# A change to a kernel

A Trainium2 kernel in Tile. Each change is traced through the code before it is run; then its result is given, and at the end why.

## The inputs

From the reference program:

~~~python
kernel_name = 'mk_perceiver_d1_seqx_r4_2cb2ee'
~~~

The reference program's inputs, by name, type and shape:

~~~text
x: float32 [16, 64, 1024]
ctx_4096: float32 [16, 1024, 1024]
L0_xattn_Wq: float32 [1024, 1024]
L0_xattn_Wk: float32 [1024, 256]
L0_xattn_Wv: float32 [1024, 256]
L0_xattn_Wo: float32 [1024, 1024]
L0_attn_wq: float32 [1024, 1024]
L0_attn_bq: float32 [1024]
L0_attn_wk: float32 [1024, 256]
L0_attn_bk: float32 [256]
L0_attn_wv: float32 [1024, 256]
L0_attn_bv: float32 [256]
L0_ffn_w_gate: float32 [2752, 1024]
L0_ffn_w_up: float32 [2752, 1024]
L0_ffn_w_down: float32 [1024, 2752]
L0_ffn_s_gate: float32 [1]
L0_ffn_s_up: float32 [1]
L0_ffn_s_down: float32 [1]
~~~

## The kernel

This version passes the check below.

~~~python
import math
from contextlib import ExitStack
import numpy as np
import concourse.bass as bass
import concourse.tile as tile
from concourse import bass_isa, mybir
from concourse.masks import make_identity
from concourse._compat import with_exitstack
F32 = mybir.dt.float32
BF = mybir.dt.bfloat16
F8 = mybir.dt.float8e4
AF = mybir.ActivationFunctionType
ALU = mybir.AluOpType
AX = mybir.AxisListType
PSUM = bass.MemoryType.PSUM
DRAM = bass.MemoryType.DRAM
P = 128
DIM = 1024
B = 16
NQ = 64
NK = 1024
NT = B * NQ // P
KC = DIM // P
HD = 32
KVD = 256
INTER = 2752
NCH = 8
CW = INTER // NCH
NIC = (INTER + P - 1) // P
LAST = INTER - (NIC - 1) * P
NW = INTER * DIM
EPS = 1e-5
SCALE = HD ** -0.5
SQRT7 = math.sqrt(7.0)
MAGIC = 12582912.0
ARENA = 201.125
@with_exitstack
def kernel_body(
    ctx: ExitStack,
    tc: tile.TileContext,
    x: bass.AP,
    ctxT: bass.AP,
    wq: bass.AP,
    wkv: bass.AP,
    wo: bass.AP,
    wq2: bass.AP,
    wkv2: bass.AP,
    bq: bass.AP,
    bk: bass.AP,
    bv: bass.AP,
    wg: bass.AP,
    wu: bass.AP,
    wd: bass.AP,
    sg: bass.AP,
    su: bass.AP,
    sd: bass.AP,
    rope: bass.AP,
    out: bass.AP,
):
    nc = tc.nc
    const = ctx.enter_context(tc.tile_pool(name="const", bufs=1))
    small = ctx.enter_context(tc.tile_pool(name="small", bufs=6))
    arenap = ctx.enter_context(tc.tile_pool(name="arena", bufs=1))
    ps_t = ctx.enter_context(tc.tile_pool(name="ps_t", bufs=1, space=PSUM))
    ps_m = ctx.enter_context(tc.tile_pool(name="ps_m", bufs=2, space=PSUM))
    ps_w_closed = ExitStack()
    ps_w = ps_w_closed.enter_context(tc.tile_pool(name="ps_w", bufs=1, space=PSUM))
    turns = [0]
    def t_tile(shape, dtype, name, n=None):
        turns[0] ^= 1
        n = turns[0] if n is None else n
        return ps_t.tile(shape, dtype, tag=f"t{n}", name=name)
    def m_tile(name):
        return ps_m.tile([P, 512], F32, tag="m", name=name)
    arena = arenap.tile([P, int(ARENA * 256)], F32, name="arena")
    def place(kb, shape, dtype=F32):
        first, n = round(kb * 256), math.prod(shape) * mybir.dt.size(dtype)
        a = arena[:, first : first + (n + 3) // 4]
        if dtype != F32:
            a = a.bitcast(dtype)
        a = a[:, : math.prod(shape)]
        if len(shape) > 1:
            names = [f"a{i}" for i in range(len(shape))]
            sizes = dict(zip(names[1:], shape[1:]))
            a = a.rearrange(f"p ({' '.join(names)}) -> p {' '.join(names)}", **sizes)
        return a
    class Ring:
        def __init__(self, *kbs):
            self.kbs, self.n = kbs, 0
        def next(self, shape, dtype=F32):
            kb = self.kbs[self.n % len(self.kbs)]
            self.n += 1
            return place(kb, shape, dtype)
    ident = const.tile([P, P], F32, name="ident")
    make_identity(nc, ident)
    ident_b = const.tile([P, P], BF, name="ident_b")
    neg_half = const.tile([P, 1], F32, name="neg_half")
    nc.gpsimd.memset(neg_half, -0.5)
    ones = const.tile([P, HD], F32, name="ones")
    nc.vector.memset(ones, 1.0)
    pick = const.tile([P, 2, HD], F32, name="pick")
    nc.vector.memset(pick, 0.0)
    for g in range(2):
        nc.vector.memset(pick[:, g, g : g + 1], 1.0)
    minus = const.tile([P, P], BF, name="minus")
    nc.vector.memset(minus, -1.0)
    bq_sb = const.tile([P, 8], F32, name="bq_sb")
    bk_sb = const.tile([P, 2], F32, name="bk_sb")
    asum = const.tile([P, 3, 2 * NCH], F32, name="asum")
    tot = const.tile([P, 3], F32, name="tot")
    wmean = const.tile([P, 3], F32, name="wmean")
    inverse = const.tile([P, 3], F32, name="inverse")
    magic = const.tile([P, 2], F32, name="magic")
    for i, c in enumerate((MAGIC, -MAGIC)):
        nc.vector.memset(magic[:, i : i + 1], c)
    wscale = const.tile([P, 3], F32, name="wscale")
    beta = const.tile([P, NT], F32, name="beta")
    cgate = const.tile([P, NT], F32, name="cgate")
    cup = const.tile([P, NT], F32, name="cup")
    dram = ctx.enter_context(tc.tile_pool(name="dram", bufs=1, space=DRAM))
    ternary = [
        [dram.tile([P, INTER], F8, name=f"ternary{m}_{c}") for c in range(NCH)] for m in range(2)
    ]
    ternary_d = dram.tile([NCH, P, INTER], F8, name="ternary2")
    ternary.append([ternary_d[c] for c in range(NCH)])
    tops = [dram.tile([1, 1024], F32, name=f"tops{i}") for i in range(2)]
    def layernorm(dst, src, name):
        made = []
        return [
            lambda: made.append(layernorm_scale(src, name)),
            lambda: nc.vector.tensor_scalar(
                dst, src, made[0][0][:, 0:1], made[0][1], ALU.subtract, ALU.mult
            ),
        ]
    def layernorm_scale(src, name):
        stats = small.tile([P, 2, 6], F32, tag="stats", name=f"st_{name}")
        for i in range(2):
            nc.vector.bn_stats(stats[:, i, :], src[:, bass.ts(i, 512)])
        mv = small.tile([P, 2], F32, tag="mv", name=f"mv_{name}")
        nc.vector.bn_aggr(mv, stats.rearrange("p a b -> p (a b)"))
        ve = small.tile([P, 1], F32, tag="ve", name=f"ve_{name}")
        nc.vector.tensor_scalar_add(ve, mv[:, 1:2], EPS)
        rstd = small.tile([P, 1], F32, tag="rstd", name=f"rs_{name}")
        nc.gpsimd.tensor_tensor(rstd, ve, neg_half, ALU.pow)
        return mv, rstd
    qa = [place(16 * g, [B * 4 * NQ]) for g in range(2)]
    queries = [a.rearrange("p (b r q) -> p b r q", r=4, q=NQ) for a in qa]
    outputs = [a.rearrange("p (t r b q) -> p t r b q", r=4, b=2, q=NQ) for a in qa]
    kv_ring = Ring(32, 40, 48, 56)
    stream = Ring(64, 80)
    x1 = [place(112 + 4 * t, [DIM]) for t in range(NT)]
    xs = [place(kb, [DIM]) for kb in (96, 100, 104, 108, 184, 188, 128, 132)]
    p_ring = Ring(*range(112, 168, 8))
    acc = place(168, [4, 256])
    shift_by = place(176, [1024])
    most = place(180, [1024])
    ws_ring, ternary_at = Ring(184, 195.75), 190.71875
    rs = place(192.25, [256])
    aside = [place(193.25 + g, [256]) for g in range(2)]
    blocks = place(176, [1024])
    turned_top = place(195.25, [HD])
    quarters = most[:, 0:P].rearrange("p (i q) -> p i q", i=4)
    def load_x(dst, t):
        nc.sync.dma_start(dst, x[bass.ts(t, P), :])
    def load(src):
        st = stream.next([KC, 512])
        nc.sync.dma_start(st, src)
        return st
    def load_queries(st, src, engine, pieces):
        n = 4 // pieces
        for i in range(pieces):
            engine.dma_start(st[:, i * n : (i + 1) * n], src[:, i * n : (i + 1) * n])
        return st
    def matmul_steps(out, lhsT, rhs, done):
        made = []
        def piece(first):
            if first:
                made.append(out())
            for k in range(0, 4) if first else range(4, KC):
                nc.tensor.matmul(
                    made[0], lhsT=lhsT(k), rhs=rhs(k), start=(k == 0), stop=(k == KC - 1)
                )
            if not first:
                done(made[0])
        return [lambda: piece(True), lambda: piece(False)]
    wkvs = place(96, [KC, 512])
    first = stream.next([KC, 512])
    for k in range(KC):
        nc.sync.dma_start(first[:, k, :], ctxT[0, 0, :, k, :])
        nc.scalar.dma_start(wkvs[:, k, :], wkv[:, k, :])
    nc.scalar.copy(ident_b, ident)
    for t in range(NT // 2):
        load_x(x1[t], t)
    wqs = [load_queries(place(144, [4, KC, P]), wq[0], nc.sync, 2)]
    second = load(ctxT[0, 1])
    wqs.append(load_queries(place(160, [4, KC, P]), wq[1], nc.sync, 1))
    for t in range(NT // 2, NT):
        load_x(x1[t], t)
    for i, s in enumerate((sg, su, sd)):
        nc.sync.dma_start(wscale[:, i : i + 1], s.to_broadcast([P, 1]))
    nc.sync.dma_start(bq_sb, bq)
    nc.sync.dma_start(bk_sb, bk)
    def transposed(dst, xn, name, tile, engines):
        for i in range(2):
            tp = tile(f"{name}_{i}")
            tp = tp.rearrange("p (k q) -> p k q", k=4)
            for k in range(4):
                nc.tensor.transpose(tp[:, k, :], xn[:, bass.ts(i * 4 + k, P)], ident)
            if engines[i] == "act":
                nc.scalar.copy(dst[i], tp)
            else:
                nc.vector.tensor_copy(dst[i], tp)
    def tt_tile(name):
        return t_tile([P, 512], F32, name)
    n1T = [[place(kb + 8 * i, [4, 512]) for i in range(2)] for kb in (48, 64)]
    n1s = x1
    def transpose1(t):
        cols = bass.ts(t % 4, P)
        dst = [a[:, :, cols] for a in n1T[t // 4]]
        transposed(dst, n1s[t], f"n1p_{t}", tt_tile, ("act", "act"))
    def query(half, g, r, xT):
        dst = queries[g][:, half * 8 : half * 8 + 8, r, :]
        return matmul_steps(
            lambda: m_tile(f"q_{half}_{g}_{r}"),
            lambda k: wqs[g][:, r, k, :],
            lambda k: xT[k // 4][:, k % 4, :],
            lambda ps: nc.scalar.mul(dst, ps.rearrange("p (b q) -> p b q", q=NQ), SCALE),
        )
    ctx_halves = {(0, 0): first, (0, 1): second}
    def load_context(b, h):
        ctx_halves[b, h] = load(ctxT[b, h])
    def project(b):
        kT = kv_ring.next([2, NK])
        v = kv_ring.next([8, KVD])
        key_steps, value_steps = [], []
        def keys(h, g):
            return matmul_steps(
                lambda: m_tile(f"k_{b}_{h}_{g}"),
                lambda k: wkvs[:, k, bass.ts(g, P)],
                lambda k: ctx_halves[b, h][:, k, :],
                lambda ps: nc.scalar.copy(kT[:, g, bass.ts(h, 512)], ps),
            )
        def values(h, kt):
            ps = m_tile(f"v_{b}_{h}_{kt}")
            for k in range(KC):
                nc.tensor.matmul(
                    ps[:, :KVD],
                    lhsT=ctx_halves[b, h][:, k, bass.ts(kt, P)],
                    rhs=wkvs[:, k, KVD:],
                    start=(k == 0),
                    stop=(k == KC - 1),
                )
            nc.scalar.copy(v[:, h * 4 + kt, :], ps[:, :KVD])
        for h in range(2):
            key_steps.append(keys(h, 0) + keys(h, 1))
            value_steps.append([lambda h=h, kt=kt: values(h, kt) for kt in range(4)])
        return kT, v, key_steps, value_steps
    def project_first(kT, v):
        keys = [m_tile(f"k_first_{g}") for g in range(2)]
        vs = [ps_w.tile([P, 2, 2, 256], F32, tag=f"w{h}", name=f"v_first_{h}") for h in range(2)]
        for k in range(KC):
            for g in range(2):
                nc.tensor.matmul(
                    keys[g],
                    lhsT=wkvs[:, k, bass.ts(g, P)],
                    rhs=first[:, k, :],
                    start=(k == 0),
                    stop=(k == KC - 1),
                )
            for kt in range(4):
                nc.tensor.matmul(
                    vs[kt // 2][:, kt % 2, 0, :],
                    lhsT=first[:, k, bass.ts(kt, P)],
                    rhs=wkvs[:, k, KVD:],
                    start=(k == 0),
                    stop=(k == KC - 1),
                )
        for g in range(2):
            nc.scalar.copy(kT[:, g, 0:512], keys[g])
        for h in range(2):
            nc.scalar.copy(v[:, 2 * h : 2 * h + 2, :], vs[h][:, :, 0, :])
    wd_flat = wd.rearrange("i h -> (i h)").rearrange("(c p f) -> c p f", c=NCH, p=P)
    HALF = INTER // 2
    pieces_of_w = [(m, c) for m in range(3) for c in range(2 * NCH)]
    loaded = []
    def half_of(a, c):
        return a[:, (c % 2) * HALF : (c % 2 + 1) * HALF]
    def weight_source(m, c):
        whole = wd_flat[c // 2] if m == 2 else (wg, wu)[m][c // 2].rearrange("p k o -> p (k o)")
        return half_of(whole, c)
    def load_piece(i):
        if i < 2 * len(pieces_of_w):
            m, c = pieces_of_w[i % len(pieces_of_w)]
            st = ws_ring.next([HALF])
            nc.sync.dma_start(st, weight_source(m, c))
            loaded.append((i, m, c, st))
    def treat_piece():
        if not loaded:
            return
        i, m, c, st = loaded.pop(0)
        if i < len(pieces_of_w):
            nc.scalar.activation(st, st, AF.Abs, accum_out=asum[:, m, c : c + 1])
        else:
            nc.scalar.activation(
                st, st, AF.Identity, scale=inverse[:, m : m + 1], bias=magic[:, 0:1]
            )
            q = place(ternary_at, [HALF], F8)
            nc.scalar.activation(q, st, AF.Sign, bias=magic[:, 1:2], saturate=False)
            nc.sync.dma_start(half_of(ternary[m][c // 2], c), q)
        if i + 2 not in (len(pieces_of_w), len(pieces_of_w) + 1):
            load_piece(i + 2)
    def thresholds():
        nc.vector.tensor_reduce(tot, asum, AX.X, ALU.add)
        nc.gpsimd.partition_all_reduce(wmean, tot, P, bass_isa.ReduceOp.add)
    def thresholds_end():
        nc.vector.tensor_scalar_mul(wmean, wmean, 1.0 / NW)
        nc.vector.tensor_scalar_add(inverse, wmean, EPS)
        nc.vector.reciprocal(inverse, inverse)
        nc.vector.tensor_tensor(wscale, wscale, wmean, ALU.mult)
        for i in range(2):
            load_piece(len(pieces_of_w) + i)
    def in_parts(to, m):
        rest = small.tile([P, 32], F32, tag="rest")
        rest = rest[:, : math.prod(m.shape[1:])].rearrange("p (a b) -> p a b", b=m.shape[2])
        nc.vector.tensor_copy(to[:, :, :, 0], m)
        nc.vector.tensor_tensor(rest, m, to[:, :, :, 0], ALU.subtract)
        nc.vector.tensor_copy(to[:, :, :, 1], rest)
        nc.vector.tensor_tensor(to[:, :, :, 2], rest, to[:, :, :, 1], ALU.subtract)
    class Unit:
        def __init__(self, n, kT, v):
            self.n, self.b, self.g, self.kT, self.v = n, n // 2, n % 2, kT, v
            self.pts = []
        def by_key(self, i):
            ws = [
                ps_w.tile([P, 2, 2, 256], F32, tag=f"w{h}", name=f"t_{self.n}_{i}_{h}")
                for h in range(2)
            ]
            for a in range(2):
                for jj in range(4):
                    rows = bass.ts(jj, HD)
                    nc.tensor.matmul(
                        ws[jj // 2][:, jj % 2, a, :],
                        lhsT=self.kT[rows, self.g, bass.ts(i * 2 + a, P)],
                        rhs=qa[self.g][rows, bass.ts(self.b, 256)],
                        start=True,
                        stop=True,
                    )
            pt = p_ring.next([4, 2, 256])
            self.pts.append(pt)
            for turn in range(2):
                mine, other = turn, 1 - turn
                nc.scalar.copy(pt[:, 2 * mine : 2 * mine + 2], ws[mine])
                m = most[:, bass.ts(other, 512)].rearrange("p (j c) -> p j c", j=2)
                w = ws[other]
                if i == 0:
                    nc.vector.tensor_reduce(m, w.rearrange("p j a c -> p j c a"), AX.X, ALU.max)
                else:
                    for a in range(2):
                        nc.vector.tensor_tensor(m, w[:, :, a], m, ALU.max)
        def reduce(self):
            nc.vector.transpose(blocks, most)
            top = small.tile([P, HD], F32, tag="top", name=f"top_{self.n}")
            nc.vector.tensor_reduce(
                top, blocks.rearrange("p (b k) -> p b k", k=HD), AX.X, ALU.max
            )
            for i in range(4):
                nc.vector.transpose(quarters[0:HD, i, :], top[bass.ts(i, HD), :])
            nc.vector.tensor_reduce(
                turned_top[0:HD], quarters[0:HD].rearrange("p i q -> p q i"), AX.X, ALU.max
            )
        def spread(self):
            row = tops[self.n % 2]
            nc.scalar.dma_start(row.rearrange("o (n c) -> (o n) c", n=HD), turned_top[0:HD])
        def everywhere(self):
            nc.scalar.dma_start(shift_by, tops[self.n % 2].to_broadcast([P, 1024]))
        def exponentials(self, i):
            pt = self.pts[i]
            by = shift_by.rearrange("p (j c) -> p j c", j=4)[:, :, None, :]
            nc.vector.tensor_tensor(pt, pt, by.to_broadcast([P, 4, 2, 256]), ALU.subtract)
            nc.scalar.activation(pt, pt, AF.Exp)
            if i == 0:
                nc.gpsimd.tensor_tensor(acc, pt[:, :, 0], pt[:, :, 1], ALU.add)
            else:
                for a in range(2):
                    nc.gpsimd.tensor_tensor(acc, acc, pt[:, :, a], ALU.add)
        def values(self, waves):
            if waves[0] == 0:
                self.po = t_tile([P, 512], F32, f"o_{self.n}", 0)
            for i in waves:
                for a in range(2):
                    kt = i * 2 + a
                    for jj in range(4):
                        nc.tensor.matmul(
                            self.po[bass.ts(jj, HD), 0:256],
                            lhsT=self.v[:, kt, bass.ts(self.g * 4 + jj, HD)],
                            rhs=self.pts[i][:, jj, a, :],
                            start=(kt == 0),
                            stop=(kt == 7),
                        )
        def finish(self):
            for jj in range(4):
                nc.tensor.matmul(
                    self.po[bass.ts(jj, HD), 256:512],
                    lhsT=ones,
                    rhs=acc[:, jj, :],
                    start=True,
                    stop=True,
                )
            nc.vector.reciprocal(rs, self.po[:, 256:512])
            view = outputs[self.g][:, self.b // 2]
            split = lambda a: a.rearrange("p (r q) -> p r q", q=NQ)
            if self.b % 2 == 0:
                nc.vector.tensor_tensor(aside[self.g], self.po[:, 0:256], rs, ALU.mult)
            else:
                nc.vector.tensor_tensor(
                    view[:, :, 1, :], split(self.po[:, 0:256]), split(rs), ALU.mult
                )
                nc.gpsimd.tensor_copy(view[:, :, 0, :], split(aside[self.g]))
    wos = []
    def project_out(t, h):
        cols = bass.ts(h, 512)
        return matmul_steps(
            lambda: m_tile(f"wo_{t}_{h}"),
            lambda k: outputs[k // 4][:, t, k % 4, :, :],
            lambda k: wos[h][:, k, :],
            lambda ps: nc.vector.tensor_tensor(xs[t][:, cols], ps, xs[t][:, cols], ALU.add),
        )
    n2T = [[place(kb, [4, 512]) for kb in kbs] for kbs in ((136, 144), (48, 56))]
    n2_ring = Ring(180, 176)
    n2s = {}
    kT2 = place(112, [2, B, NQ])
    v2 = place(120, [NT, KVD])
    sh2_ring = Ring(152, 154)
    oS = place(156, [2, 4, 2, NQ])
    sS = place(160, [4, 2, NQ])
    parts2 = [place(162 + 2 * i, [8, 4, HD], BF) for i in range(2)]
    p2_ring = Ring(136, 144)
    biased_ring = Ring(172, 174)
    turned_ring = Ring(168, 170)
    rope_sb = place(192.25, [2 * NQ])
    bv_sb = place(192.75, [KVD])
    wkvs2 = place(32, [KC, 512])
    wqs2 = []
    swap = [(i + HD // 2) % HD for i in range(HD)]
    def norm2(t):
        n2s[t] = n2_ring.next([DIM])
        for step in layernorm(n2s[t], xs[t], f"n2_{t}"):
            step()
    def transpose2(t, tile):
        half, tl = t // 4, t % 4
        cols = bass.ts(tl, P)
        transposed([a[:, :, cols] for a in n2T[half]], n2s[t], f"n2p_{t}", tile, ("act", "dve"))
    def rotary(dst, ps, bias):
        split = lambda a: a.rearrange("p (b q) -> p b q", q=NQ)
        cos, sin = (
            rope_sb[:, None, i * NQ : (i + 1) * NQ].to_broadcast([P, 8, NQ]) for i in range(2)
        )
        biased, turned = biased_ring.next([512]), turned_ring.next([512])
        nc.scalar.activation(biased, ps, AF.Identity, bias=bias)
        nc.vector.stream_shuffle(turned, biased, swap)
        nc.vector.tensor_tensor(split(turned), split(turned), sin, ALU.mult)
        nc.gpsimd.tensor_tensor(split(biased), split(biased), cos, ALU.mult)
        nc.gpsimd.tensor_tensor(dst, split(biased), split(turned), ALU.add)
    def project2(half):
        bs = slice(half * 8, half * 8 + 8)
        def chunk(name, dst, w, col, bias):
            return matmul_steps(
                lambda: m_tile(f"{name}_{half}"),
                lambda k: w(k, col),
                lambda k: n2T[half][k // 4][:, k % 4, :],
                lambda ps: rotary(dst, ps, bias),
            )
        def values(tl):
            ps = m_tile(f"v2_{half}_{tl}")
            for k in range(KC):
                nc.tensor.matmul(
                    ps[:, :KVD],
                    lhsT=n2T[half][k // 4][:, k % 4, bass.ts(tl, P)],
                    rhs=wkvs2[:, k, KVD:],
                    start=(k == 0),
                    stop=(k == KC - 1),
                )
            nc.vector.tensor_tensor(v2[:, half * 4 + tl, :], ps[:, :KVD], bv_sb, ALU.add)
        steps = []
        kv_weight = lambda k, g: wkvs2[:, k, bass.ts(g, P)]
        for g in range(2):
            steps += chunk(f"k2_{g}", kT2[:, g, bs, :], kv_weight, g, bk_sb[:, g : g + 1])
        steps += [lambda tl=tl: values(tl) for tl in range(4)]
        for g in range(2):
            for r in range(4):
                n = g * 4 + r
                steps += chunk(
                    f"q2_{n}",
                    queries[g][:, bs, r, :],
                    lambda k, r, g=g: wqs2[g][:, r, k, :],
                    r,
                    bq_sb[:, n : n + 1],
                )
        return steps
    class Tile2:
        def __init__(self, t, w):
            self.t, self.w = t, w
        def by_query(self):
            t = self.t
            s = self.w.rearrange("p j (c k) -> p j c k", k=NQ)
            for c in range(8):
                b2, g, rp = c // 4, c // 2 % 2, c % 2
                for jj in range(4):
                    rows = bass.ts(jj, HD)
                    nc.tensor.matmul(
                        s[:, jj, c, :],
                        lhsT=qa[g][rows, bass.ds((2 * t + b2) * 256 + rp * P, P)],
                        rhs=kT2[rows, g, 2 * t + b2, :],
                        start=True,
                        stop=True,
                    )
            top = small.tile([P, 4, 8], F32, tag="top32", name=f"top2_{t}")
            nc.vector.tensor_reduce(top, s, AX.X, ALU.max)
            self.top = top
        def shift(self):
            in_parts(parts2[self.t % 2], self.top.rearrange("p j c -> p c j"))
        def turn(self):
            tp = t_tile([P, 8 * P], BF, f"shp2_{self.t}")
            for c in range(8):
                nc.tensor.transpose(
                    tp[:, bass.ts(c, P)],
                    parts2[self.t % 2][:, c].rearrange("p j k -> p (j k)"),
                    ident_b,
                )
            self.sh = sh2_ring.next([2, 2, 256], BF)
            nc.scalar.copy(self.sh.rearrange("p b g c -> p (b g c)"), tp)
        def by_key(self):
            t = self.t
            s = self.w.rearrange("p j (g c) -> p j g c", g=2)
            for b2 in range(2):
                for jj in range(4):
                    rows = bass.ts(jj, HD)
                    nc.tensor.matmul(
                        self.w[bass.ts(b2, NQ), jj, :],
                        lhsT=minus[rows, 0:NQ],
                        rhs=self.sh[rows, b2].rearrange("p g c -> p (g c)"),
                        start=True,
                        stop=False,
                    )
            for g in range(2):
                for b2 in range(2):
                    for jj in range(4):
                        rows = bass.ts(jj, HD)
                        b = 2 * t + b2
                        nc.tensor.matmul(
                            s[bass.ts(b2, NQ), jj, g, :],
                            lhsT=kT2[rows, g, b, :],
                            rhs=qa[g][rows, bass.ts(b, 256)],
                            start=False,
                            stop=(g == 1),
                        )
            self.p = p2_ring.next([4, 2, 256])
            nc.scalar.activation(
                self.p.rearrange("p j g c -> p (j g c)"),
                self.w.rearrange("p j c -> p (j c)"),
                AF.Exp,
                scale=SCALE,
            )
        def values(self):
            t, p, w = self.t, self.p, self.w
            for g in range(2):
                for jj in range(4):
                    for b2 in range(2):
                        rows = bass.ts(b2, NQ)
                        nc.tensor.matmul(
                            w[bass.ts(jj, HD), b2, bass.ts(g, 256)],
                            lhsT=v2[rows, t, bass.ts(g * 4 + jj, HD)],
                            rhs=p[rows, jj, g, :],
                            start=True,
                            stop=True,
                        )
            for g in range(2):
                for jj in range(4):
                    for b2 in range(2):
                        rows = bass.ts(b2, NQ)
                        nc.tensor.matmul(
                            w[bass.ts(jj, HD), 2 + b2, 0:256],
                            lhsT=pick[rows, g, :],
                            rhs=p[rows, jj, g, :],
                            start=(g == 0),
                            stop=(g == 1),
                        )
            for b2 in range(2):
                nc.scalar.copy(
                    oS[:, :, :, b2, :], w[:, b2].rearrange("p (g r q) -> p g r q", g=2, q=NQ)
                )
            nc.scalar.copy(
                sS.rearrange("p r b q -> p b r q"),
                w[:, 2:4, 0:256].rearrange("p b (r q) -> p b r q", q=NQ),
            )
        def finish(self):
            t, w = self.t, self.w
            flat = lambda a: a.rearrange("p b q -> p (b q)")
            for r in range(4):
                nc.tensor.transpose(w[:, 2, bass.ts(r, P)], flat(sS[:, r]), ident)
            for g in range(2):
                for r in range(4):
                    nc.tensor.transpose(w[:, g, bass.ts(r, P)], flat(oS[:, g, r]), ident)
            rt = small.tile([P, 4, 4, 2], F32, tag="rt", name=f"rt_{t}")
            nc.vector.reciprocal(
                rt, w[:, 2].rearrange("p (r j c) -> p r j c", r=4, j=4)[:, :, :, 0:2]
            )
            done = oS.rearrange("p g r b q -> p g (r b q)")
            for g in range(2):
                nc.vector.tensor_tensor(
                    done[:, g].rearrange("p (j r d) -> p r j d", j=4, r=4),
                    w[:, g].rearrange("p (r j d) -> p r j d", r=4, j=4),
                    rt[:, :, :, g : g + 1].to_broadcast([P, 4, 4, HD]),
                    ALU.mult,
                )
            nc.gpsimd.tensor_tensor(xs[t], xs[t], done.rearrange("p g c -> p (g c)"), ALU.add)
    xn3_at, xq_at = 180, 166
    xqT = [
        place(kb, [KC, P], BF)
        for kb in (176, 178, 193.75, 195.75, 168.5, 170.5, 93.9375, 28)
    ]
    inter = [
        place(kb, [INTER]) for kb in (48, 58.75, 69.5, 80.25, 0, 10.75, 136, 146.75)
    ]
    wb_ring = Ring(32, 34.6875, 37.375, 40.0625, 91.25, 42.75)
    relu_ring = Ring(45.4375, 192.25)
    prod_ring = Ring(172.5, 174)
    wds = [place(112 + c if c < 16 else 6 + c, [DIM], F8) for c in range(NIC)]
    q_ring = Ring(157.5, 162.875)
    qT_ring = Ring(48, 59)
    xq3 = {}
    wbs = {}
    def quantize(t):
        xn = place(xn3_at, [DIM])
        statistics, normalize = layernorm(xn, xs[t], f"n3_{t}")
        b = beta[:, t : t + 1]
        rb = small.tile([P, 1], F32, tag="rb", name=f"rb_{t}")
        def magnitude():
            normalize()
            nc.vector.tensor_reduce(b, xn, AX.X, ALU.add, apply_absolute_value=True)
        def rounded():
            nc.vector.tensor_scalar_mul(b, b, 1.0 / DIM)
            nc.vector.tensor_scalar_add(rb, b, EPS)
            nc.vector.reciprocal(rb, rb)
            nc.vector.tensor_scalar(xn, xn, SQRT7, rb, ALU.mult, ALU.mult)
            nc.vector.tensor_scalar(xn, xn, -8.0, 7.0, ALU.max, ALU.min)
            xq3[t] = place(xq_at, [DIM], BF)
            nc.vector.tensor_scalar(xq3[t], xn, MAGIC, MAGIC, ALU.add, ALU.subtract)
            nc.gpsimd.tensor_tensor(cgate[:, t : t + 1], b, wscale[:, 0:1], ALU.mult)
            nc.gpsimd.tensor_tensor(cup[:, t : t + 1], b, wscale[:, 1:2], ALU.mult)
        return [statistics, magnitude, rounded]
    def transpose3(t):
        tp = t_tile([P, KC, P], BF, f"xqp_{t}")
        for k in range(KC):
            nc.tensor.transpose(tp[:, k, :], xq3[t][:, bass.ts(k, P)], ident_b)
        nc.scalar.copy(xqT[t], tp)
    def fetch(n):
        wbs[n] = []
        for i in range(2):
            q = wb_ring.next([KC, CW], F8)
            nc.sync.dma_start(q.rearrange("p k o -> p (k o)"), ternary[i][n % NCH])
            wbs[n].append(q)
    def gate_up(n, t, banks):
        c = n % NCH
        relu, prod = relu_ring.next([CW]), prod_ring.next([CW])
        for i in range(2):
            ps = banks(i)
            for k in range(KC):
                nc.tensor.matmul(
                    ps[:, :CW],
                    lhsT=xqT[t][:, k, :],
                    rhs=wbs[n][i][:, k, :],
                    start=(k == 0),
                    stop=(k == KC - 1),
                )
            if i == 0:
                nc.scalar.activation(relu, ps[:, :CW], AF.Relu, scale=cgate[:, t : t + 1])
        nc.vector.scalar_tensor_tensor(
            prod, ps[:, :CW], cup[:, t : t + 1], relu, ALU.mult, ALU.mult
        )
        nc.gpsimd.tensor_tensor(inter[t][:, bass.ts(c, CW)], prod, relu, ALU.mult)
    cos_down, q8, qTs = {}, {}, {}
    def quantize8(t):
        gamma = small.tile([P, 1], F32, tag="gamma", name=f"gamma_{t}")
        rg = small.tile([P, 1], F32, tag="rg", name=f"rg_{t}")
        def magnitude():
            nc.vector.tensor_reduce(gamma, inter[t], AX.X, ALU.max, apply_absolute_value=True)
            nc.vector.tensor_scalar_add(rg, gamma, EPS)
            nc.vector.reciprocal(rg, rg)
        def scale():
            nc.vector.tensor_scalar(inter[t], inter[t], 127.0, rg, ALU.mult, ALU.mult)
        def rounded():
            q8[t] = q_ring.next([INTER], BF)
            nc.vector.tensor_scalar(q8[t], inter[t], MAGIC, MAGIC, ALU.add, ALU.subtract)
            co = small.tile([P, 1], F32, tag="co", name=f"co_{t}")
            nc.vector.tensor_scalar(co, gamma, 1.0 / 127.0, wscale[:, 2:3], ALU.mult, ALU.mult)
            cos_down[t] = co
        return [magnitude, scale, rounded]
    def fetch_down():
        wd_rows = ternary_d.rearrange("c p f -> (c p f)").rearrange("(i h) -> i h", h=DIM)
        nc.gpsimd.memset(wds[NIC - 1][LAST:], 0.0)
        for c0, c1 in ((0, 16), (16, NIC - 1)):
            nc.sync.dma_start(
                place(112 if c0 == 0 else 22, [c1 - c0, DIM], F8),
                wd_rows[c0 * P : c1 * P].rearrange("(c p) h -> p c h", p=P),
            )
        nc.sync.dma_start(wds[NIC - 1][:LAST], wd_rows[(NIC - 1) * P :])
    def transpose8(t):
        def piece(c0):
            if c0 == 0:
                qTs[t] = qT_ring.next([NIC, P], BF)
                nc.gpsimd.memset(qTs[t][LAST:, NIC - 1, :], 0.0)
            q, qT = q8[t], qTs[t]
            n = min(8, NIC - c0)
            tp = t_tile([P, 8, P], BF, f"qp_{t}_{c0}")
            full = n if c0 + n < NIC else n - 1
            for c in range(full):
                nc.tensor.transpose(tp[:, c, :], q[:, bass.ts(c0 + c, P)], ident_b)
            if full < n:
                nc.tensor.transpose(tp[:LAST, full, :], q[:, (NIC - 1) * P :], ident_b)
            nc.scalar.copy(qT[:, c0 : c0 + full, :], tp[:, :full, :])
            if full < n:
                nc.scalar.copy(qT[:LAST, NIC - 1, :], tp[:LAST, full, :])
        return [lambda c0=c0: piece(c0) for c0 in range(0, NIC, 8)]
    def down(t, h, inside=None):
        cols = bass.ts(h, 512)
        ps = m_tile(f"d_{t}_{h}")
        for c in range(NIC):
            nc.tensor.matmul(
                ps,
                lhsT=qTs[t][:, c, :],
                rhs=wds[c][:, cols],
                start=(c == 0),
                stop=(c == NIC - 1),
            )
            if inside and c == NIC // 2:
                inside()
        nc.vector.scalar_tensor_tensor(
            xs[t][:, cols], ps, cos_down[t], xs[t][:, cols], ALU.mult, ALU.add
        )
        nc.sync.dma_start(out[bass.ts(t, P), cols], xs[t][:, cols])
    fillers = []
    def fill(n=1):
        for _ in range(n):
            if fillers:
                fillers.pop(0)()
    with tc.manual_schedule():
        kT, v, key_steps, value_steps = project(0)
        project_first(kT, v)
        norms = [layernorm(n1s[t], x1[t], f"n1_{t}") for t in range(NT)]
        for t in range(NT + 1):
            if t < NT:
                norms[t][0]()
            if t:
                norms[t - 1][1]()
        for i in range(2):
            load_piece(i)
        for t in range(NT // 2):
            key_steps[1][t]()
            transpose1(t)
        unit, last = Unit(0, kT, v), None
        for half in range(2):
            for g in range(2):
                for r in range(4):
                    for step in query(half, g, r, n1T[half]):
                        step()
                    if half == 0 and g == 1:
                        transpose1(4 + r)
                    if half == 1 and r % 2 == 0:
                        unit.by_key(2 * g + r // 2)
                    treat_piece()
                    if half == 1 and g == 1 and r == 2:
                        unit.reduce()
        unit.spread()
        load_context(1, 0)
        fillers += value_steps[1]
        unit.everywhere()
        tiles = [(kT, v)]
        for n in range(2 * B):
            b = n // 2
            if n % 2 == 0:
                fill(len(fillers))
                if b + 1 < B:
                    load_context(b + 1, 1)
                    kT, v, key_steps, value_steps = project(b + 1)
                    tiles.append((kT, v))
                    for h in range(2):
                        fillers += key_steps[h] + value_steps[h]
                else:
                    for t in range(4):
                        load_x(xs[t], t)
                    nc.sync.dma_start(wkvs2, wkv2)
                    for h in range(2):
                        for t in (4, 5):
                            fillers += project_out(t, h)
                    for t in (0, 1):
                        for h in range(2):
                            fillers += project_out(t, h)
                        fillers += [lambda t=t: norm2(t)]
            following = Unit(n + 1, *tiles[(n + 1) // 2]) if n + 1 < 2 * B else None
            for i in range(4):
                if following:
                    following.by_key(i)
                    if i == 3:
                        following.reduce()
                if n < 8 or i % 2 == 0 and (n, i) != (8, 0) or i == 3 and n % 2 == 1:
                    treat_piece()
                if n == 8 and i < 2:
                    (thresholds, thresholds_end)[i]()
                if i == 1 and n % 2 == 1:
                    if b + 2 < B:
                        load_context(b + 2, 0)
                    elif b + 2 == B:
                        wos.append(load(wo[0]))
                fill()
                if i == 1:
                    unit.exponentials(0)
                if i == 2:
                    unit.exponentials(2)
                    unit.values((0, 1))
                if i == 3:
                    unit.values((2, 3))
                if following and i == 3:
                    following.spread()
                fill()
                if following and i == 3:
                    following.everywhere()
                if last and i == 0:
                    last.finish()
                if i == 1:
                    unit.exponentials(1)
                if i == 2:
                    unit.exponentials(3)
            if n == 2 * B - 4:
                for t in (4, 5):
                    load_x(xs[t], t)
            if n == 2 * B - 3:
                wos.append(load(wo[1]))
            if n == 2 * B - 2:
                for t in (6, 7):
                    load_x(xs[t], t)
            last, unit = unit, following
        fill(len(fillers))
        for t in (2, 3):
            for h in range(2):
                fillers += project_out(t, h)
            fillers += [lambda t=t: (transpose2(t - 2, m_tile), norm2(t))]
        fill(3)
        last.finish()
        fill(len(fillers))
        for h in range(2):
            fillers += project_out(6, h)
        fillers += [lambda: transpose2(2, m_tile)]
        for h in range(2):
            fillers += project_out(7, h)
        fill(len(fillers))
        transpose2(3, m_tile)
        nc.sync.dma_start(rope_sb, rope)
        nc.sync.dma_start(bv_sb, bv.to_broadcast([P, KVD]))
        for g in range(2):
            wqs2.append(load_queries(stream.next([4, KC, P]), wq2[g], nc.sync, 1))
        for p in parts2:
            nc.gpsimd.memset(p, 0.0)
        for n, step in enumerate(project2(0)):
            step()
            if n % 2 == 1 and n < 8:
                norm2(4 + n // 2)
            if n % 2 == 1 and 2 < n < 10:
                transpose2(4 + n // 2 - 1, tt_tile)
        fillers += project2(1)
        ps_w_closed.close()
        ps_w2 = ps_w_closed.enter_context(tc.tile_pool(name="ps_w2", bufs=1, space=PSUM))
        w = ps_w2.tile([P, 4, 512], F32, name="w2")
        fill(2)
        for t in range(NT):
            two = Tile2(t, w)
            late = t >= NT // 2
            if t == NT // 2 - 2:
                for n in range(2):
                    fetch(n)
            if t == NT // 2:
                fill(len(fillers))
                fetch(2)
                steps = [(n, tt) for n in range(NCH) for tt in range(NT // 2)]
                steps[:12] = [s for s in steps[:12] if s[1] < 3] + [(n, 3) for n in range(3)]
                def beside(n, tt):
                    gate_up(n, tt, lambda i: m_tile(f"gu_{n}_{tt}_{i}"))
                    if tt == NT // 2 - 1:
                        fetch(n + 3)
                fillers += [lambda s=s: beside(*s) for s in steps]
                fill(2)
            pieces = quantize(t - 1) if t else []
            def piece():
                if pieces:
                    pieces.pop(0)()
            two.by_query()
            fill()
            two.shift()
            fill()
            two.turn()
            fill()
            piece()
            if late:
                fill()
            piece()
            two.by_key()
            fill()
            piece()
            if late:
                fill()
            two.values()
            fill()
            two.finish()
            if t:
                transpose3(t - 1)
            if t % 4 < 2 or late:
                fill()
        fill(len(fillers))
        pieces = quantize(NT - 1)
        pieces[0]()
        steps = [(n, t) for n in range(NCH, 2 * NCH) for t in range(NT // 2, NT)]
        steps[:12] = [s for s in steps[:12] if s[1] < NT - 1] + [s for s in steps[:12] if s[1] == NT - 1]
        beside = {9 + 2 * i: step for i, step in enumerate(sum(map(quantize8, range(4)), []))}
        beside[0] = lambda: (pieces[1](), fetch_down())
        beside[2] = pieces[2]
        beside[6] = lambda: transpose3(NT - 1)
        for t in range(2):
            for i, step in enumerate(transpose8(t)):
                beside[14 + 8 * t + 2 * i] = step
            beside[20 + 8 * t] = lambda t=t: (down(t, 0), down(t, 1))
        more = None
        for i, (n, t) in enumerate(steps):
            if i == 2:
                ps_w_closed.close()
                more = ctx.enter_context(tc.tile_pool(name="ps_g", bufs=4, space=PSUM))
            if more:
                gate_up(n, t, lambda j: more.tile([P, 512], F32, tag="g", name=f"g_{n}_{t}_{j}"))
            else:
                gate_up(n, t, lambda j: m_tile(f"gu_{n}_{t}_{j}"))
            if i in beside:
                beside[i]()
            if t == NT - 1 and n + 3 < 2 * NCH:
                fetch(n + 3)
        for step in transpose8(2):
            step()
        for t in range(2, NT):
            if t + 2 < NT:
                for step in quantize8(t + 2):
                    step()
            down(t, 0)
            following = transpose8(t + 1) if t + 1 < NT else []
            for step in following[:2]:
                step()
            down(t, 1, following[2] if following else None)
def _rope_constants():
    inv = np.float32(1.0) / np.float32(10000.0) ** (
        np.arange(0, HD, 2, dtype=np.float32) / np.float32(HD)
    )
    ang = np.arange(NQ, dtype=np.float32)[:, None] * inv.astype(np.float32)[None, :]
    rows = np.arange(P) % (HD // 2)
    sign = np.where(np.arange(P) % HD < HD // 2, -1.0, 1.0).astype(np.float32)
    cos, sin = np.cos(ang).astype(np.float32), np.sin(ang).astype(np.float32)
    return np.concatenate([cos.T[rows], sin.T[rows] * sign[:, None]], axis=1)
def _query_weights(w):
    return w.reshape(KC, P, 2, 4, 4, HD).transpose(2, 1, 4, 0, 3, 5).reshape(2, P, 4, KC, P)
def _kv_weights(wk, wv):
    return np.concatenate([wk, wv], axis=1).reshape(KC, P, 512).transpose(1, 0, 2)
def _up_weights(w):
    return w.reshape(NCH, CW, KC, P).transpose(0, 3, 2, 1)
def kernel(**inputs):
    import concourse.bacc as bacc
    from concourse.bass_utils import run_bass_kernel_spmd
    a = {k: np.asarray(v) for k, v in inputs.items()}
    arrays = {
        "x": a["x"].reshape(B * NQ, DIM),
        "ctxT": a["ctx_4096"].reshape(B, 2, 512, KC, P).transpose(0, 1, 4, 3, 2),
        "wq": _query_weights(a["L0_xattn_Wq"]),
        "wkv": _kv_weights(a["L0_xattn_Wk"], a["L0_xattn_Wv"]),
        "wo": a["L0_xattn_Wo"]
        .reshape(2, 4, 4, HD, 2, 512)
        .transpose(4, 1, 3, 0, 2, 5)
        .reshape(2, P, 8, 512),
        "wq2": _query_weights(a["L0_attn_wq"]),
        "wkv2": _kv_weights(a["L0_attn_wk"], a["L0_attn_wv"]),
        "bq": a["L0_attn_bq"].reshape(2, 4, 4, HD).transpose(1, 3, 0, 2).reshape(P, 8),
        "bk": a["L0_attn_bk"].reshape(2, P).T,
        "bv": a["L0_attn_bv"].reshape(1, KVD),
        "wg": _up_weights(a["L0_ffn_w_gate"]),
        "wu": _up_weights(a["L0_ffn_w_up"]),
        "wd": a["L0_ffn_w_down"].T,
        "sg": a["L0_ffn_s_gate"].reshape(1, 1),
        "su": a["L0_ffn_s_up"].reshape(1, 1),
        "sd": a["L0_ffn_s_down"].reshape(1, 1),
        "rope": _rope_constants(),
    }
    arrays = {f"in_{k}": np.ascontiguousarray(v) for k, v in arrays.items()}
    nc = bacc.Bacc("TRN2", target_bir_lowering=False, num_devices=1)
    args = [
        nc.dram_tensor(k, v.shape, mybir.dt.from_np(v.dtype), kind="ExternalInput").ap()
        for k, v in arrays.items()
    ]
    args.append(nc.dram_tensor("out_0", (B * NQ, DIM), F32, kind="ExternalOutput").ap())
    with tile.TileContext(nc) as tc:
        kernel_body(tc, *args)
    r = run_bass_kernel_spmd(nc, [arrays], core_ids=[0])
    return r.results[0]["out_0"].reshape(B, NQ, DIM)
~~~

## The check

Each version is built for the chip and then run in the instruction-level simulator with its race detector on. The run must end, and the outputs must be finite and agree with the reference within bounds. A version can fail by a data race, a semaphore race, a deadlock, NaN or inf, wrong values, a read of memory that it has not written, or a refusal by the build. The simulator fills memory that was never written with NaN and refuses most reads of bytes that still belong to an earlier tile. Tile gives a tile its slot at its first write; tiles of one tag take their slots in the order in which the code first writes them, while other ready work may be reordered; a deadlock over slots is found when the kernel is built.

## Change 1, to the kernel above

~~~diff
--- before.py
+++ after.py
@@ -626,7 +626,7 @@
     relu_ring = Ring(45.4375, 192.25)
     prod_ring = Ring(172.5, 174)
     wds = [place(112 + c if c < 16 else 6 + c, [DIM], F8) for c in range(NIC)]
-    q_ring = Ring(157.5, 162.875)
+    q_ring = Ring(157.5, 163)
     qT_ring = Ring(48, 59)
     xq3 = {}
     wbs = {}
@@ -690,8 +690,9 @@
         def scale():
             nc.vector.tensor_scalar(inter[t], inter[t], 127.0, rg, ALU.mult, ALU.mult)
         def rounded():
-            q8[t] = q_ring.next([INTER], BF)
-            nc.vector.tensor_scalar(q8[t], inter[t], MAGIC, MAGIC, ALU.add, ALU.subtract)
+            q8[t] = q_ring.next([NIC * P], BF)
+            nc.gpsimd.memset(q8[t][:, INTER:], 0.0)
+            nc.vector.tensor_scalar(q8[t][:, :INTER], inter[t], MAGIC, MAGIC, ALU.add, ALU.subtract)
             co = small.tile([P, 1], F32, tag="co", name=f"co_{t}")
             nc.vector.tensor_scalar(co, gamma, 1.0 / 127.0, wscale[:, 2:3], ALU.mult, ALU.mult)
             cos_down[t] = co
@@ -707,20 +708,10 @@
         nc.sync.dma_start(wds[NIC - 1][:LAST], wd_rows[(NIC - 1) * P :])
     def transpose8(t):
         def piece(c0):
-            if c0 == 0:
-                qTs[t] = qT_ring.next([NIC, P], BF)
-                nc.gpsimd.memset(qTs[t][LAST:, NIC - 1, :], 0.0)
-            q, qT = q8[t], qTs[t]
-            n = min(8, NIC - c0)
-            tp = t_tile([P, 8, P], BF, f"qp_{t}_{c0}")
-            full = n if c0 + n < NIC else n - 1
-            for c in range(full):
-                nc.tensor.transpose(tp[:, c, :], q[:, bass.ts(c0 + c, P)], ident_b)
-            if full < n:
-                nc.tensor.transpose(tp[:LAST, full, :], q[:, (NIC - 1) * P :], ident_b)
-            nc.scalar.copy(qT[:, c0 : c0 + full, :], tp[:, :full, :])
-            if full < n:
-                nc.scalar.copy(qT[:LAST, NIC - 1, :], tp[:LAST, full, :])
+            if c0:
+                return
+            qTs[t] = qT_ring.next([NIC, P], BF)
+            nc.sync.dma_start(qTs[t], q8[t], transpose=True)
         return [lambda c0=c0: piece(c0) for c0 in range(0, NIC, 8)]
     def down(t, h, inside=None):
         cols = bass.ts(h, 512)
~~~

### Trace

1. The hunks, in order.
- `q_ring = Ring(157.5, 163)`: the second arena offset moves up by 0.125 KiB.
- `rounded()`: `q8[t]` grows from `[INTER]` to `[NIC * P]` bf16. A GpSimd memset fills the tail, and the vector write is cut to `[:, :INTER]`.
- `transpose8`: three pieces of TensorE transposes through `ps_t` tags `t0`/`t1`, the ScalarE copies and the GpSimd memset of `qTs[t][LAST:, ...]` go. The first piece now issues one `nc.sync.dma_start(qTs[t], q8[t], transpose=True)`, and the others return.

2. Sizes. `NIC = (2752 + 127) // 128 = 22`, and `LAST = 2752 - 21*128 = 64`. `NIC * P = 2816` bf16 elements is 5632 bytes, exactly 5.5 KiB. The slots of `q_ring` become [157.5, 163.0) and [163.0, 168.5). Do they touch each other or live neighbours? `inter[7]` is at 146.75 with 10.75 KiB, ending at 157.5. `xqT[4]` starts at 168.5. Both edges meet exactly and neither overlaps. The old second slot ended at 162.875 + 5.375 = 168.25, so the only newly used bytes are [168.25, 168.5). Their earlier users are `turned_ring` (168) and `acc`, both from finished phases. The arena is one tile, so total space is unchanged.

3. Does slot 163 collide with `xq3[7]` at 166 to 168? `transpose3(NT - 1)` is `beside[6]`. `quantize8` steps sit at 9 + 2*i: `rounded` for t=0 is 13, t=1 is 19, t=2 is 25 and t=3 is 31. The first write to slot 163 is at 19, later in program order than the read at 6. Tile adds the WAR wait from the overlapping access on `arena`. Closed.

4. Who writes every byte of `q8[t]`? `nc.gpsimd.memset(q8[t][:, INTER:], 0.0)` writes columns 2752 to 2815 on 128 partitions. `q8[t][:, :INTER]` is written by the vector `tensor_scalar`. Their union is 0 to 2815, all that the DMA reads. The two writes are disjoint: bytes 5504 to 5631 against 0 to 5503. The memset target is SBUF, legal for GpSimd. The vector op has one tensor input and equal shapes `[128, 2752]`. No NaN tail remains.

5. Order of producers and the DMA. For t=0: `rounded` at i=13, then `transpose8(0)` pieces at 14, 16 and 18; only the `c0 == 0` piece acts. For t=1: `rounded` at 19 and the DMA at 22. Is the DMA ordered after both writers on different engines? Both overlap its source in `arena`, and Tile tracks RAW per access and generates the waits, so both engines are waited on. `q8[2]` reuses slot 157.5 at i=25; its memset and vector write must follow the DMA read of `q8[0]` at i=14. Tile's WAR wait goes to that DMA's completion.

6. Destination `qTs[t]`. `[22, 128]` bf16 is 5.5 KiB: [48, 53.5) and [59, 64.5). These lie inside `inter[0]` (48 to 58.75) and `inter[1]` (58.75 to 69.5). Could the DMA overwrite `inter[0]` before it is read? The last reader of `inter[0]` is the vector op that produces `q8[0]`, which the DMA also waits for. For t=1 the same holds with `inter[1]`. For t=2, `transpose8(2)` follows the loop, after `down(0, ...)` at `beside[20]`, whose matmuls are the last readers of slot 48. For t=3, slot 59 follows `down(1)` at 28. In the final loop, t+1=4 writes slot 48 after `down(2, 0)` is issued, but that takes slot 59's neighbour into question: `qTs[2]` is in slot 48, `qTs[3]` in 59 and `qTs[4]` in 48.

7. Checking that last case: `transpose8(t + 1)` is called between `down(t, 0)` and `down(t, 1)`. At t=2 it writes `qTs[3]` in slot 59, while `down(2, 1)` reads slot 48. At t=3 it writes slot 48 while `down(3, 1)` reads 59. Slots alternate, so step 6's doubt is gone. The write at t=3 waits for the `down(2, 1)` matmuls, already issued.

8. `q8` in that loop: at t=2, `quantize8(4)` writes slot 157.5, last read by the DMA of `q8[2]`, issued before the loop. At t=3, `quantize8(5)` writes slot 163 after the DMA of `q8[3]`, issued in trip t=2. At the end, `quantize8(7)` runs in trip t=5, after `transpose8(5)` in trip t=4. `following[2]` is still a callable (three pieces: c0 = 0, 8, 16) and returns at once.

9. Queue order on SP: can a DMA transpose block something its own inputs need? It waits for vector and GpSimd work earlier in program order. `fetch(n + 3)` calls and output stores behind it come later and feed later work. Every dependency points backwards, so no cycle forms. Removed PSUM tiles `qp_*` leave `t0`/`t1` without these users; the last remaining user is `xqp_7`, so no rotation depends on them.

10. Is the transpose legal? The Trainium skill's DMA page asks for SP or ACT, a destination in SBUF, a 2-byte dtype, a partition dimension that is a multiple of 16, and 32-byte alignment. SP issues it; bf16; 128 partitions; 157.5, 163, 48 and 59 KiB are all multiples of 32 bytes. No cast or accumulate is present. The source is SBUF; that page's alternatives table does not bar it, and it names an SBUF→SBUF DmaTranspose. The destination pattern `[[row,128],[128,22],[1,128]]` steps along the partition in its later dims and stays within 2816 elements.

11. Is more than one transposing stream in flight? The page warns that streams from different queues corrupt each other. All transposes here come from `nc.sync`, one stream, and there are no collectives or remote writes. Ordinary DMAs beside a transpose need nothing by that page.

12. Shape and layout. The source is `[128, 2816]`, the destination `[128, 22, 128]`. The needed result is `qT[p, c, q] = q8[q, c*128 + p]`, as `down` pairs `qTs[t][:, c, :]` with `wds[c]`, rows c*128 + p. Blocked 128-column transposition gives exactly that. An interleaved order (p*22 + c) would give wrong values, and a strict two-dimensional shape check would refuse the build. The printed text does not decide how the builder splits a 3-D destination; the Trainium skill does not say. The block order is the natural reading of a leading partition dim with an outer block count.

13. Values. Rounded integers up to 127 in magnitude are exact in bf16, and the transpose moves bits. Chunk 21 rows 64 to 127 come from the zeroed columns, and `wds[NIC - 1][LAST:]` is zeroed by `fetch_down`, so the product is 0.

14. Weighing: bytes, ordering, slot reuse and hardware limits close. The riskiest new access is the DMA's write of `qTs[t]` over `inter[t]`; the read chain `inter[t]` → `q8[t]` → DMA closes it. What remains open is how the builder takes the 2-D source with the 3-D destination: a refusal would come first, wrong block order second. Neither follows from the printed lines, so the forecast is a pass.

Verdict before the run: it passes the check (chance of passing: 66 in 100).

### Result

The version passed the check.

## Why change 1 passed

A near version produced NaN or inf:

~~~text
NonfiniteError: the PE array's copy of I-9969's weights has 9 nan elements, 0.054931640625%
~~~

From that version to this one:

~~~diff
--- before.py
+++ after.py
@@ -627,5 +627,5 @@
     prod_ring = Ring(172.5, 174)
     wds = [place(112 + c if c < 16 else 6 + c, [DIM], F8) for c in range(NIC)]
-    q_ring = Ring(157.5, 162.875)
+    q_ring = Ring(157.5, 163)
     qT_ring = Ring(48, 59)
     xq3 = {}
@@ -691,6 +691,7 @@
             nc.vector.tensor_scalar(inter[t], inter[t], 127.0, rg, ALU.mult, ALU.mult)
         def rounded():
-            q8[t] = q_ring.next([INTER], BF)
-            nc.vector.tensor_scalar(q8[t], inter[t], MAGIC, MAGIC, ALU.add, ALU.subtract)
+            q8[t] = q_ring.next([NIC * P], BF)
+            nc.gpsimd.memset(q8[t][:, INTER:], 0.0)
+            nc.vector.tensor_scalar(q8[t][:, :INTER], inter[t], MAGIC, MAGIC, ALU.add, ALU.subtract)
             co = small.tile([P, 1], F32, tag="co", name=f"co_{t}")
             nc.vector.tensor_scalar(co, gamma, 1.0 / 127.0, wscale[:, 2:3], ALU.mult, ALU.mult)
@@ -708,11 +709,8 @@
     def transpose8(t):
         def piece(c0):
-            if c0 == 0:
-                qTs[t] = qT_ring.next([NIC, P], BF)
-                nc.gpsimd.memset(qTs[t][LAST:, NIC - 1, :], 0.0)
-            q, qT = q8[t], qTs[t]
-            for c in range(c0, min(c0 + 8, NIC)):
-                w = P if c < NIC - 1 else LAST
-                (nc.sync.dma_start(qT[:, c, :], q[:, c * P : c * P + P], transpose=True) if w == P else None)
+            if c0:
+                return
+            qTs[t] = qT_ring.next([NIC, P], BF)
+            nc.sync.dma_start(qTs[t], q8[t], transpose=True)
         return [lambda c0=c0: piece(c0) for c0 in range(0, NIC, 8)]
     def down(t, h, inside=None):
~~~

The easiest place to break is the last chunk, `qTs[t][:, NIC - 1, :]`. `down` loads it as weights on all 128 partitions, although only `LAST` = 64 rows carry data.

The near version started a transpose only where `w == P`. Chunk 21 got `None`, so only `memset(qTs[t][LAST:, NIC - 1, :], 0.0)` wrote it and rows 0 to 63 kept old arena bytes. For slot 48 these are `inter[0]` floats, for slot 59 `inter[1]`, read as bf16. A low half of a float can have any bits, so a few read as NaN. That fits the message: 9 of 128·128 = 16384 weights is 0.054931640625%. Likely I-9969 is the matmul on that chunk; the message does not name the tile. `arena` is one tile, so the stale bytes belong to no earlier tile.

Here one `dma_start(qTs[t], q8[t], transpose=True)` covers 22·128 = 2816 columns. The vector op writes `[:, :INTER]`, the memset the other 64, and `Ring(157.5, 163)` gives the 5632 bytes room. The memset also matters because a NaN weight times the zero rows of `wds[NIC - 1]` would still be NaN.

The original kernel was protected by `nc.scalar.copy(qT[:LAST, NIC - 1, :], ...)`. The rule comes from the code: every element a matmul reads from reused arena bytes needs a write made since their earlier use.

On a chip. No chip run of this version is shown, and a pass in the simulator leaves that open.

The trace in hindsight. The forecast was right. Steps 4 and 13 decided it: columns 0 to 2815 are all written, and chunk 21 rows 64 to 127 come out zero.

Step 2's "Their earlier users are `turned_ring` (168) and `acc`" is incomplete: `wqs[1]`, 16 KiB at 160, also covered [168.25, 168.5). That phase is finished too.

Step 6's "t+1=4 writes slot 48 after `down(2, 0)` is issued" is true but loose: that write happens in trip t=3, and the last reader it waits for is `down(2, 1)`, as step 7 says.

Step 12 guessed the block order of the 3-D destination; the pass settles that in the simulator, as it does the build's acceptance. Step 14 ranked the overwrite of `inter[t]` riskiest, not the coverage of chunk 21. Its "`qTs[t]` over `inter[t]`" is false from t=2 on: there the two slots hold earlier `qTs` data, and the `down` matmuls of t-2 are the reads to wait for.

To carry over. When a transpose through PSUM is replaced by DMA transposes into reused arena bytes, check that the partial last chunk is written on every partition the matmul loads, padding included.
